# A change to a kernel

A Trainium2 kernel in raw Bass. Each change is traced through the code before it is run; then its result is given, and at the end why.

## The inputs

From the reference program:

~~~python
kernel_name = 'mk_gnn_resnorm_d4_gnn_r32_5c7e2c'
~~~

The reference program's inputs, by name, type and shape:

~~~text
x: float32 [3125, 96]
src: int32 [103125]
dst: int32 [103125]
edge_attr_96: float32 [103125, 96]
edge_weight: float32 [103125]
L0_gnn_weight: float32 [96, 96]
L0_gnn_bias: float32 [96]
L1_gnn_W1: float32 [96, 96]
L1_gnn_b1: float32 [96]
L1_gnn_W2: float32 [96, 96]
L1_gnn_b2: float32 [96]
L1_gnn_W3: float32 [96, 96]
L1_gnn_b3: float32 [96]
L2_gnn_W1: float32 [96, 96]
L2_gnn_b1: float32 [96]
L2_gnn_W2: float32 [96, 96]
L2_gnn_b2: float32 [96]
L2_gnn_gn1_w: float32 [96]
L2_gnn_gn1_b: float32 [96]
L2_gnn_gn1_a: float32 [96]
L2_gnn_gn2_w: float32 [96]
L2_gnn_gn2_b: float32 [96]
L2_gnn_gn2_a: float32 [96]
L3_gnn_Wq: float32 [96, 96]
L3_gnn_bq: float32 [96]
L3_gnn_Wk: float32 [96, 96]
L3_gnn_bk: float32 [96]
L3_gnn_We: float32 [96, 96]
L3_gnn_be: float32 [96]
L3_gnn_Wv: float32 [96, 96]
L3_gnn_bv: float32 [96]
~~~

## The kernel

This version passes the check below. Parts that the changes do not touch are left out, as marked.

~~~python
from contextlib import ExitStack
import numpy as np
import concourse.bass as bass
from concourse import mybir
F32 = mybir.dt.float32
BF16 = mybir.dt.bfloat16
I32 = mybir.dt.int32
ALU = mybir.AluOpType
ACT = mybir.ActivationFunctionType
AX = mybir.AxisListType
P = 128
HALF_P = P // 2
# ... lines 13 to 28 left out
ET = NG * G
# ... lines 30 to 45 left out
NQ = ET // Q4
SLOTS = 8
ROUNDS = NQ // SLOTS
# ... lines 49 to 54 left out
assert NG % 2 == 1 and NT % 5 == 0 and NQ - SLOTS * ROUNDS == 2 and CELLS < 1 << 24
# ... lines 56 to 86 left out
def reaches(step, n):
    return not isinstance(step, int) or step >= n
def later(i, s, n):
    return i + (s + n) // SLOTS, (s + n) % SLOTS
def build_adjacency(nc, key, dst_i, w_cols, src_flat, dst_flat, key_dram, dstf_dram, adj):
    ctx = ExitStack()
    with ctx:
# ... lines 94 to 106 left out
        before = mem.sb("before", [P, P], BF16)
# ... lines 108 to 131 left out
        def _(sp):
# ... lines 133 to 143 left out
            with sp.Fori(1, NG // 2) as i:
# ... lines 145 to 150 left out
        def _(act):
# ... lines 152 to 154 left out
            with act.Fori(0, NT) as t:
# ... lines 156 to 160 left out
        def _(pool):
# ... lines 162 to 180 left out
            with pool.Fori(0, NG // 2) as i:
# ... lines 182 to 186 left out
        def _(pe):
# ... lines 188 to 208 left out
            with pe.Fori(0, NG // 2) as i:
# ... lines 210 to 212 left out
        def _(dve):
# ... lines 214 to 267 left out
            with dve.Fori(0, NG // 2 - 1) as i:
# ... lines 269 to 297 left out
def first_pass(nc, x_nm, adj, adj_count, adj_weight, x, agg):
    ctx = ExitStack()
    with ctx:
# ... lines 301 to 323 left out
        def _(sp):
# ... lines 325 to 327 left out
            def store(t, s):
                sp.wait_ge(counts_ready, t + 1)
                sp.dma_start(count_rows[bass.ds(t, 1)].squeeze(0), count[:, s]).then_inc(stored[s], 16)
                sp.wait_ge(weights_ready, t + 1)
                sp.dma_start(weight_rows[bass.ds(t, 1)].squeeze(0), weight[:, s]).then_inc(stored[s], 16)
            load(0, 0)
            load(1, 1)
            with sp.Fori(0, NT // 2 - 1) as i:
                for s in range(2):
                    store(2 * i + s, s)
                    load(2 * i + s + 2, s)
            store(NT - 3, 0)
            load(NT - 1, 0)
            store(NT - 2, 1)
            store(NT - 1, 0)
# ... lines 343 to 345 left out
        def _(act):
# ... lines 347 to 356 left out
            with act.Fori(1, NT // 2) as i:
# ... lines 358 to 363 left out
        def _(pe):
# ... lines 365 to 375 left out
            with pe.Fori(1, NT // 2) as i:
# ... lines 377 to 380 left out
        def _(dve):
# ... lines 382 to 404 left out
            with dve.Fori(1, NT // 2) as i:
# ... lines 406 to 410 left out
def add_edges(nc, key, dst_f, ring_col, in_reach, parts, hi_f, strip, x_lanes, ident, ci, x, w_blocks, c_blocks, last_stored):
    ctx = ExitStack()
    with ctx:
# ... lines 414 to 463 left out
        def rounds(eng, body, apart):
# ... lines 465 to 467 left out
            if apart < LAST_ROUND:
                with eng.Fori(apart, LAST_ROUND) as r:
# ... lines 470 to 473 left out
        def is_last(g):
            return isinstance(g, int) and g == NG - 1
# ... lines 476 to 514 left out
        def _(act):
# ... lines 516 to 527 left out
            def convert(r, n):
                if n == 0:
                    act.wait_ge(block_done, r - 1)
                    if reaches(r, 3):
# ... lines 532 to 536 left out
            def body(r, batches):
                for k in batches:
                    g, s = 4 * r - 2 + k, k % 2
                    act.wait_ge(lo_ready, g + 1)
                    for j in range(G):
# ... lines 542 to 544 left out
                        if j % 2 == 1:
                            done.then_inc(parts_ready, 1)
                            u = 4 * k + j // 2
                            if u in CONVERT_AT and reaches(r, 2):
# ... lines 549 to 555 left out
        def _(pe):
# ... lines 557 to 564 left out
            def body(r, batches):
                for k in batches:
                    g, s = 4 * r - 2 + k, k % 2
                    at = spots(g)
                    for u in range(2):
                        q = 2 * g + u
                        pe.wait_ge(hot_ready, q + 1)
                        if reaches(q, 2):
# ... lines 573 to 576 left out
                        for m in range(Q4):
# ... lines 578 to 582 left out
                            last = nc.tensor.matmul(ps_odeg[:], hot_lo[s][:, 0, e, :], hot_hi[s][:, e, :],
                                                    start=isinstance(g, int) and g == 0 and e == 0, stop=is_last(g) and e == G - 1)
# ... lines 585 to 592 left out
        def _(dve):
# ... lines 594 to 636 left out
            def add(q, u, at):
                cells = strip[:, :, :, bass.ds(at, REACH)]
                if reaches(q, 1):
                    dve.wait_ge(added, q)
                dve.wait_ge(multiplied, q + 1)
                nc.vector.tensor_tensor(cells, cells, ps_four[u][:, :, 0:NT * REACH].rearrange("p c (t n) -> p c t n", n=REACH),
                                        ALU.add).then_inc(added, 1)
# ... lines 644 to 649 left out
            def body(r, batches):
                if r < 2:
                    dve.wait_ge(strip_clear, r + 1)
                if reaches(r, 3):
                    dve.wait_ge(heads_clear, 2 * (r - 2))
                    dve.wait_ge(overlap_clear, (r - 3) // SLOTS_B + 1)
                if reaches(r, 4):
                    dve.wait_ge(tails_clear, 2 * (r - 3))
                ats = columns(4 * r - 2 + batches[0], 2 * len(batches))
                for k in batches:
# ... lines 660 to 662 left out
                    closes = k == 0 and reaches(r, 2)
# ... lines 664 to 706 left out
            dve.wait_ge(added, NQ)
# ... lines 708 to 712 left out
def graph_layers(nc, w_blocks, c_blocks, weights, rows, columns, kvq_w, kvq_b, kv_dram, q3_dram, ident, ci, x, eps, last_stored):
# ... lines 714 to 720 left out
    with ctx:
# ... lines 722 to 896 left out
        def _(act):
# ... lines 898 to 911 left out
            def deviation(b):
                act.wait_ge(var_ready, b + 1)
                nc.scalar.activation(sd[:], mv[:, 1:2], ACT.Sqrt, bias=eps[:, 0:1]).then_inc(sd_ready, 1)
# ... lines 915 to 928 left out
            for k in range(PASSES):
                for b in range(NT):
# ... lines 931 to 939 left out
                    if k == 0:
                        if b > 0:
                            deviation(b - 1)
# ... lines 943 to 947 left out
                        if b == NT - 1:
                            deviation(b)
# ... lines 950 to 1114 left out
        def _(dve):
# ... lines 1116 to 1175 left out
            def normalise(j, n):
                b = j % NT
                a = y[j % 2]
                nc.vector.bn_stats(st[0:L], a[0:L])
                dve.drain()
                nc.vector.bn_aggr(mv[0:L], st[0:L])
                dve.drain()
                dve.sem_inc(var_ready, 1)
                dve.wait_ge(sd_ready, n + 1)
                nc.vector.reciprocal(sd[0:L], sd[0:L])
                dve.drain()
                nc.vector.tensor_scalar(x[0:L, b, :], a[0:L], mv[0:L, 0:1], sd[0:L], ALU.subtract, ALU.mult).then_inc(x_ready, 1)
            def finish(j):
# ... lines 1189 to 1191 left out
                if k == 0:
                    nc.vector.tensor_tensor(y[j % 2][0:L], out, x[0:L, b, :], ALU.add).then_inc(prod_read, 1)
                    dve.drain()
                    normalise(j, b)
# ... lines 1196 to 1203 left out
                normalise(j, NT + b)
# ... lines 1205 to 1441 left out
def convolutions(nc, adj_count, adj_weight, weights, rows, columns, ident, x, w_deg, eps):
    W_PASSES, C_PASSES = 3, 2
    SLOTS = PB
    NG_READY = NT // PB
    ctx = ExitStack()
    with ctx:
# ... lines 1448 to 1492 left out
        def _(sp):
# ... lines 1494 to 1504 left out
            for k in range(PASSES):
                with sp.Fori(1 if k == 0 else 0, NT // SLOTS) as i:
# ... lines 1507 to 1510 left out
        def _(act):
            act.wait_ge(dis_max, 1)
            nc.scalar.activation(dis[:], dis[:], ACT.Sqrt).then_inc(dis_sqrt, 1)
            for k in range(PASSES):
                def hand_over(i):
                    act.wait_ge(g_ready, NG_READY * k + i + 1)
                    for j in range(SLOTS):
                        if not (k == 0 and isinstance(i, int)):
# ... lines 1519 to 1521 left out
                with act.Fori(1, NT // SLOTS) as i:
# ... lines 1523 to 1537 left out
        def _(pe):
# ... lines 1539 to 1541 left out
            for k in range(PASSES):
# ... lines 1543 to 1548 left out
                with pe.Fori(0, NT // SLOTS) as i:
# ... lines 1550 to 1682 left out
def examine_edges(nc, src_i, dst_i, dst_cols, src_cols, dst_flat, w_cols, dstf_dram, key, dst_f, rel, minus_node, first_node,
                  in_reach, is_sorted, parts, hi_f, ring_col, strip, ident, eps):
    ctx = ExitStack()
    with ctx:
# ... lines 1687 to 1695 left out
        steps = mem.sb("steps", [P, NQ])
# ... lines 1697 to 1702 left out
        turn = mem.sb("turn", [1, NQ])
        start = mem.sb("start", [1, NQ])
# ... lines 1705 to 1787 left out
        def _(dve):
# ... lines 1789 to 1824 left out
            nc.vector.tensor_tensor(by_four(reach[:]), by_four(ps_first[:, 0:ET]), steps[:].unsqueeze(2).broadcast_to((P, NQ, Q4)), ALU.subtract)
            nc.vector.tensor_tensor(by_four(rel[:]), by_four(dst_f[:]), steps[:].unsqueeze(2).broadcast_to((P, NQ, Q4)), ALU.subtract)
# ... lines 1827 to 1884 left out
            for t in range(NT):
                if t == H:
                    last.then_inc(xT_ps, 1)
                    pe.wait_ge(xT_ready, 1)
                at = t % H * P
                last = nc.tensor.transpose(acc[0:D, at:at + P], x[:, t, :], ident[:])
            last.then_inc(xT_ps, 1)
            pe.wait_ge(xT_ready, 2)
            pe.wait_ge(ones_ready, 1)
            pe.wait_ge(loaded, 32)
            for t in range(NT):
                if t >= 4:
                    pe.wait_ge(kvq_read[t % 2], t // 2 - 1)
                at = (t % 4) * BANK
                nc.tensor.matmul(acc[:, at:at + 3 * D], xT[:, t * P:(t + 1) * P], wkvq[:], start=True, stop=True).then_inc(kvq_ps, 1)
        @block.vector
        def _(dve):
            nc.vector.memset(zero[:], 0.0)
            nc.vector.memset(xT[D:D + 1, :], 1.0).then_inc(ones_ready, 1)
            for t in range(1, NT, 2):
                dve.wait_ge(kvq_ps, t + 1)
                at = (t % 4) * BANK
                nc.vector.tensor_copy(kvq[:, t, :], acc[:, at:at + 3 * D]).then_inc(kvq_read[1], 1)
def attention_windowed(nc, attr_T, we, src_i, rel, minus_node, first_node, dstf_dram, kv_dram, q3_dram, ident, x, eps, out):
    ctx = ExitStack()
    with ctx:
        mem = Phase(nc, ctx, "attention_windowed")
        iota_i = mem.sb("viota_i", [P, SPAN_Q], I32)
        iota = mem.sb("viota", [P, SPAN_Q])
        wes = mem.sb("vwe", [D + 1, D])
        attr = mem.sb("vattr", [D + 1, SLOTS, Q4 * P])
        drow = mem.sb("vdrow", [Q_LANES, SLOTS, Q4 * P])
        q_rows = mem.sb("q_rows", [Q_LANES, SLOTS, D], BF16)
        hot = [mem.sb(f"hot{s}", [P, Q4, SPAN_Q]) for s in range(SLOTS)]
        hot_T = [mem.sb(f"hot_T{s}", [Q_LANES, Q4, P], BF16) for s in range(SLOTS)]
        far = [mem.sb(f"far{s}", [Q_LANES, Q4 * P]) for s in range(2)]
        one = mem.sb("one", [P, 1])
        src4 = [mem.sb(f"vsrc4_{s}", [P, Q4], I32) for s in range(SLOTS)]
        kv = [mem.sb(f"vkv{s}", [P, Q4, 2 * D]) for s in range(SLOTS)]
        prod = mem.sb("vprod", [P, Q4, D])
        score = mem.sb("vscore", [P, Q4, HEADS])
        msg = [mem.sb(f"vmsg{s}", [P, Q4, ROWW]) for s in range(SLOTS)]
        sums_T = mem.sb("sums_T", [ROWW, Q_ROWS])
        tile_T = mem.sb("tile_T", [ROWW, LANES])
        z = mem.sb("z", [P, HEADS])
        res = mem.sb("res", [P, D])
        st = mem.sb("st", [P, 6])
        mv = mem.sb("mv", [P, 2])
        sd = mem.sb("sd", [P, 1])
        ps_e = [mem.ps(f"vps_e{s}", [P, Q4, D]) for s in range(2)]
        ps_q = [mem.ps(f"vps_q{s}", [P, Q4, D]) for s in range(2)]
        ps_s = [mem.ps(f"vps_s{s}", [ROWW, SPAN_Q]) for s in range(2)]
        ps_o = mem.ps("vps_o", [P, BANK])
        idle = mem.sb("idle", [P, BANK], BF16)
        ps_idle = mem.ps("ps_idle", [P, BANK])
        loaded = mem.sem("loaded")
        iota_ready = mem.sem("iota_ready")
        ones_ready = mem.sem("ones_ready")
        one_ready = mem.sem("one_ready")
        idle_ready = mem.sem("idle_ready")
        edges_landed = [mem.sem(f"edges_landed{s}") for s in range(SLOTS)]
        src_ready = mem.sem("src_ready")
        kv_landed = [mem.sem(f"kv_landed{s}") for s in range(SLOTS)]
        hot_ready = mem.sem("hot_ready")
        far_ready = mem.sem("far_ready")
        hot_T_ready = mem.sem("hot_T_ready")
        eq_ready = mem.sem("eq_ready")
        clip_ready = mem.sem("clip_ready")
        exp_ready = mem.sem("exp_ready")
        msg_ready = mem.sem("msg_ready")
        sums_ready = mem.sem("sums_ready")
        sums_added = mem.sem("sums_added")
        turned_ps = mem.sem("turned_ps")
        turned_read = mem.sem("turned_read")
        tile_ready = mem.sem("tile_ready")
        var_ready = mem.sem("var_ready")
        sd_ready = mem.sem("sd_ready")
        out_ready = mem.sem("out_ready")
        out_stored = mem.sem("out_stored")
        past_waits = mem.sem("past_waits")
# ... lines 1965 to 1970 stand in the diff
            sp.dma_start(wes[:], we).then_inc(loaded, 16)
            sp.wait_ge(ones_ready, 1)
            q3_rows = q3_dram.rearrange("n (k c) -> (n k) c", k=QPARTS)
            def load(i, s):
                q = SLOTS * i + s
                if reaches(q, SLOTS):
                    sp.wait_ge(far_ready, q - SLOTS + 1)
                    sp.wait_ge(eq_ready, q - SLOTS + 1)
                sp.dma_start(attr[0:D, s, :], attr_T[:, bass.ds(q * (Q4 * P), Q4 * P)]).then_inc(edges_landed[s], 16)
                sp.dma_start(drow[:, s, :], dstf_dram[bass.ds(q * (Q4 * P), Q4 * P)].partition_broadcast(Q_LANES)).then_inc(edges_landed[s], 16)
                at = sp.value_load(first_node[0:1, bass.ds(q, 1)], min_val=0, max_val=N)
                sp.dma_start(q_rows[:, s, :], q3_rows[bass.ds(at * QPARTS, Q_LANES), :]).then_inc(edges_landed[s], 16)
            def store(t):
                sp.wait_ge(out_ready, t + 1)
                sp.dma_start(out[bass.ds(t * L, L), :], x[0:L, bass.ds(t, 1), :].squeeze(1)).then_inc(out_stored, 16)
            for i in range(3):
# ... lines 1987 to 1995 stand in the diff
                store(t)
            sp.wait_ge(out_stored, 16 * NT)
        @block.gpsimd
        def _(pool):
            nc.gpsimd.iota(iota_i[:], pattern=[[1, SPAN_Q]], base=0, channel_multiplier=0).then_inc(iota_ready, 1)
            def gather(i, s):
                q = SLOTS * i + s
                pool.wait_ge(src_ready, q + 1)
                if reaches(q, SLOTS):
                    pool.wait_ge(msg_ready, q - SLOTS + 1)
                pool.sem_inc(past_waits, 1)
                for k in range(Q4):
                    nc.gpsimd.indirect_dma_start(
                        out=kv[s][:, k, :], out_offset=None, in_=kv_dram,
                        in_offset=bass.IndirectOffsetOnAxis(ap=src4[s][:, k:k + 1], axis=0)).then_inc(kv_landed[s], 16)
            for s in range(SLOTS):
                gather(0, s)
            with pool.Fori(1, ROUNDS) as i:
                for s in range(SLOTS):
                    gather(i, s)
            for s in range(NQ - SLOTS * ROUNDS):
                gather(ROUNDS, s)
        @block.scalar
        def _(act):
            def indices(i, s):
                q = SLOTS * i + s
                if reaches(q, SLOTS):
                    act.wait_ge(kv_landed[s], 16 * Q4 * i)
                nc.scalar.activation(src4[s][:], src_i[:, bass.ds(q * Q4, Q4)], ACT.Copy).then_inc(src_ready, 1)
            def turned_hot(i, s):
                q = SLOTS * i + s
                act.wait_ge(edges_landed[s], 48 * (i + 1))
                nc.scalar.activation(far[s % 2][:], drow[:, s, :], ACT.Abs, bias=minus_node[0:Q_LANES, bass.ds(q, 1)]).then_inc(far_ready, 1)
                act.wait_ge(far_ready, q + 1)
                if reaches(q, SLOTS):
                    act.wait_ge(eq_ready, q - SLOTS + 1)
                nc.scalar.activation(hot_T[s][:].rearrange("p k e -> p (k e)"), far[s % 2][:], ACT.Relu, scale=-1.0,
                                     bias=one[0:Q_LANES]).then_inc(hot_T_ready, 1)
            def weigh(i, s):
                act.wait_ge(clip_ready, SLOTS * i + s + 1)
                nc.scalar.activation(msg[s][:, :, D:ROWW], score[:], ACT.Exp,
                                     scale=1.0 / float(np.sqrt(np.float32(HD)))).then_inc(exp_ready, 1)
            def deviation(t):
                act.wait_ge(var_ready, t + 1)
                nc.scalar.activation(sd[0:L], mv[0:L, 1:2], ACT.Sqrt, bias=eps[0:L, 0:1]).then_inc(sd_ready, 1)
            def take_tile(t, groups):
                act.wait_ge(sums_added, groups)
                if reaches(t, 1):
                    act.wait_ge(turned_ps, t)
                nc.scalar.activation(tile_T[:], sums_T[:, bass.ds(t * L, L)], ACT.Copy).then_inc(tile_ready, 1)
            for s in range(SLOTS):
                indices(0, s)
            act.wait_ge(one_ready, 1)
            turned_hot(0, 0)
            turned_hot(0, 1)
            for s in range(SLOTS):
# ... lines 2052 to 2078 stand in the diff
        def _(pe):
            pe.wait_ge(loaded, 16)
            def edges(i, s):
                q = SLOTS * i + s
                pe.wait_ge(edges_landed[s], 48 * (i + 1))
                pe.wait_ge(hot_T_ready, q + 1)
                if reaches(q, 2):
                    pe.wait_ge(clip_ready, q - 1)
                for k in range(Q4):
                    nc.tensor.matmul(ps_e[s % 2][:, k, :], attr[:, s, k * P:(k + 1) * P], wes[:], start=True, stop=True)
                for k in range(Q4):
                    last = nc.tensor.matmul(ps_q[s % 2][:, k, :], hot_T[s][:, k, :], q_rows[:, s, :], start=True, stop=True)
                last.then_inc(eq_ready, 1)
            def add_up(i, s):
                q = SLOTS * i + s
                pe.wait_ge(msg_ready, q + 1)
                pe.wait_ge(hot_ready, q + 1)
                if reaches(q, 2):
                    pe.wait_ge(sums_added, q - 1)
                for k in range(Q4):
                    last = nc.tensor.matmul(ps_s[s % 2][:], msg[s][:, k, :], hot[s][:, k, :], start=k == 0, stop=k == Q4 - 1)
                last.then_inc(sums_ready, 1)
            def turn_sums(t):
                pe.wait_ge(tile_ready, t + 1)
                if reaches(t, 1):
                    pe.wait_ge(turned_read, t)
                nc.tensor.transpose(ps_o[0:L, 0:ROWW], tile_T[:], ident[0:ROWW, 0:ROWW]).then_inc(turned_ps, 1)
            edges(0, 0)
            for s in range(SLOTS):
                edges(*later(0, s, 1))
                add_up(0, s)
            def keep_busy(n):
                for _ in range(n):
                    nc.tensor.matmul(ps_idle[:], idle[:, 0:P], idle[:], start=True, stop=True)
            def round_of(i):
# ... lines 2114 to 2120 stand in the diff
            pe.wait_ge(idle_ready, 1)
            round_of(1)
            with pe.Fori(2, ROUNDS) as i:
                round_of(i)
            for s in range(NQ - SLOTS * ROUNDS):
                if SLOTS * ROUNDS + s + 1 < NQ:
                    edges(ROUNDS, s + 1)
                add_up(ROUNDS, s)
            turn_sums(NT - 1)
        @block.vector
        def _(dve):
            nc.vector.memset(one[:], 1.0).then_inc(one_ready, 1)
            nc.vector.memset(idle[:], 0.0).then_inc(idle_ready, 1)
            nc.vector.memset(attr[D:D + 1, :, :], 1.0).then_inc(ones_ready, 1)
            nc.vector.memset(sums_T[:], 0.0)
            dve.wait_ge(iota_ready, 1)
            nc.vector.tensor_copy(iota[:], iota_i[:])
            dve.drain()
            def prepare(i, s):
                q = SLOTS * i + s
                if reaches(q, SLOTS):
                    dve.wait_ge(sums_ready, q - SLOTS + 1)
                nc.vector.tensor_tensor(hot[s][:], iota[:].unsqueeze(1).broadcast_to((P, Q4, SPAN_Q)),
                                        rel[:, bass.ds(q * Q4, Q4)].unsqueeze(2).broadcast_to((P, Q4, SPAN_Q)),
                                        ALU.is_equal).then_inc(hot_ready, 1)
            def attend(i, s):
                q = SLOTS * i + s
                dve.wait_ge(kv_landed[s], 16 * Q4 * (i + 1))
                dve.wait_ge(eq_ready, q + 1)
                nc.vector.tensor_tensor(prod[:], kv[s][:, :, 0:D], ps_q[s % 2][:], ALU.mult)
                dve.drain()
                nc.vector.tensor_tensor(prod[:], prod[:], ps_e[s % 2][:], ALU.mult)
                dve.drain()
                nc.vector.reduce_sum(score[:].rearrange("p k h -> p (k h)"), prod[:].rearrange("p k (h c) -> p (k h) c", c=HD), axis=AX.X)
                dve.drain()
                nc.vector.tensor_scalar(score[:], score[:], CLIP, -CLIP, ALU.min, ALU.max).then_inc(clip_ready, 1)
            def weigh(i, s):
                dve.wait_ge(exp_ready, SLOTS * i + s + 1)
                nc.vector.tensor_tensor(msg[s][:, :, 0:D].rearrange("p k (h c) -> p k h c", c=HD),
                                        kv[s][:, :, D:2 * D].rearrange("p k (h c) -> p k h c", c=HD),
                                        msg[s][:, :, D:ROWW].unsqueeze(3).broadcast_to((P, Q4, HEADS, HD)),
                                        ALU.mult).then_inc(msg_ready, 1)
            def add(i, s):
                q = SLOTS * i + s
                at = dve.value_load(first_node[0:1, bass.ds(q, 1)], min_val=0, max_val=N)
                dve.wait_ge(sums_ready, q + 1)
                nc.vector.tensor_tensor(sums_T[:, bass.ds(at, SPAN_Q)], sums_T[:, bass.ds(at, SPAN_Q)], ps_s[s % 2][:], ALU.add).then_inc(sums_added, 1)
            def divide(t):
                dve.wait_ge(turned_ps, t + 1)
                nc.vector.tensor_scalar(z[0:L], ps_o[0:L, D:ROWW], 1e-6, None, ALU.add)
                dve.drain()
                nc.vector.reciprocal(z[0:L], z[0:L])
                dve.drain()
                nc.vector.tensor_tensor(res[0:L].rearrange("p (h c) -> p h c", c=HD), ps_o[0:L, 0:D].rearrange("p (h c) -> p h c", c=HD),
                                        z[0:L].unsqueeze(2).broadcast_to((L, HEADS, HD)), ALU.mult).then_inc(turned_read, 1)
                dve.wait_ge(turned_read, t + 1)
                nc.vector.tensor_tensor(res[0:L], x[0:L, bass.ds(t, 1), :].squeeze(1), res[0:L], ALU.add)
                dve.drain()
                nc.vector.bn_stats(st[0:L], res[0:L])
            def variance(t):
                dve.drain()
                nc.vector.bn_aggr(mv[0:L], st[0:L]).then_inc(var_ready, 1)
            def normalise(t):
                dve.wait_ge(sd_ready, t + 1)
# ... lines 2185 to 2215 stand in the diff
    with ctx:
        mem = Phase(nc, ctx, "attention_general")
        dstf = mem.sb("adstf", [P, ET])
        dst_off = mem.sb("adst_off", [P, ET])
        dump_i = mem.sb("adump_i", [P, 1], I32)
        dump = mem.sb("adump", [P, 1])
        before = mem.sb("abefore", [P, P])
        zero = mem.sb("azero", [P, 26 * ROWW])
        wes = mem.sb("awe", [D + 1, D])
        attr = mem.sb("attr", [D + 1, 2, Q4 * P])
        drow = mem.sb("drow", [P, 2, Q4 * P])
        eq = mem.sb("aeq", [P, 2, Q4, P])
        eqb = mem.sb("aeqb", [P, Q4, P])
        earlier = mem.sb("aearlier", [P, Q4])
        first_off = mem.sb("afirst_off", [P, Q4])
        src4 = [mem.sb(f"src4_{s}", [P, Q4], I32) for s in range(2)]
        dst4 = [mem.sb(f"dst4_{s}", [P, Q4], I32) for s in range(2)]
        row4 = [mem.sb(f"row4_{s}", [P, Q4], I32) for s in range(2)]
        kv = [mem.sb(f"kv{s}", [P, Q4, 2 * D]) for s in range(2)]
        qg = [mem.sb(f"qg{s}", [P, Q4, D]) for s in range(2)]
        prod = mem.sb("prod", [P, Q4, D])
        score = mem.sb("score", [P, Q4, HEADS])
        msg = [mem.sb(f"msg{s}", [P, Q4, ROWW]) for s in range(2)]
        pay = [mem.sb(f"apay{s}", [P, Q4, ROWW]) for s in range(2)]
        other = mem.sb("other", [P, NT, ROWW])
        ps_e = [mem.ps(f"ps_e{s}", [P, Q4, D]) for s in range(2)]
        ps_m = [mem.ps(f"ps_m{s}", [P, Q4, ROWW]) for s in range(2)]
        loaded = mem.sem("loaded")
        consts_ready = mem.sem("consts_ready")
        zero_ready = mem.sem("zero_ready")
        zeroed = mem.sem("zeroed")
        attr_ones = mem.sem("attr_ones")
        edges_landed = [mem.sem(f"edges_landed{s}") for s in range(2)]
        kv_landed = [mem.sem(f"kv_landed{s}") for s in range(2)]
        prep_ready = mem.sem("prep_ready")
        e_ready = mem.sem("e_ready")
        clip_ready = mem.sem("clip_ready")
        exp_ready = mem.sem("exp_ready")
        msg_ready = mem.sem("msg_ready")
        sums_ready = mem.sem("sums_ready")
        pay_ready = mem.sem("pay_ready")
        row_landed = [mem.sem(f"arow_landed{k}") for k in range(Q4)]
        sums_back = mem.sem("sums_back")
        past_waits = mem.sem("past_waits")
        block = ctx.enter_context(nc.Block())
        CLIP = 5.0 * float(np.sqrt(np.float32(HD)))
        @block.sync
        def _(sp):
            sp.dma_start(wes[:], we).then_inc(loaded, 16)
            sp.wait_ge(attr_ones, 1)
            def load(q, s, first=False):
                if not first:
                    sp.wait_ge(prep_ready, q - 1)
                    sp.wait_ge(e_ready, q - 1)
                sp.dma_start(attr[0:D, s, :], attr_T[:, bass.ds(q * (Q4 * P), Q4 * P)]).then_inc(edges_landed[s], 16)
                sp.dma_start(drow[:, s, :], dstf_dram[bass.ds(q * (Q4 * P), Q4 * P)].partition_broadcast(P)).then_inc(edges_landed[s], 16)
            load(0, 0, True)
            load(1, 1, True)
            with sp.Fori(1, NQ // 2) as i:
                for s in range(2):
                    load(2 * i + s, s)
            for k in range(Q4):
                sp.wait_ge(row_landed[k], 16 * NQ)
            for tile, sums in ((total, sums_dram[0]), (other, sums_dram[1])):
                sp.dma_start(tile[:], sums[0:NPAD, :].rearrange("(t p) c -> p t c", p=P)).then_inc(sums_back, 16)
        @block.gpsimd
        def _(pool):
            nc.gpsimd.iota(dump_i[:], pattern=[[1, 1]], base=NPAD, channel_multiplier=1)
            nc.gpsimd.memset(before[:], 1.0)
            pool.drain()
            nc.gpsimd.affine_select(out=before[:], in_=before[:], compare_op=ALU.is_gt, fill=0.0, base=0,
                                    pattern=[[-1, P]], channel_multiplier=1).then_inc(consts_ready, 1)
            pool.wait_ge(zeroed, 16 * NACC)
            last_node = pool.to_reg(NPAD - 1)
            last_row = pool.to_reg(ACC_ROWS - 1)
            def gather(q, s, k):
                nc.gpsimd.indirect_dma_start(
                    out=kv[s][:, k, :], out_offset=None, in_=kv_dram,
                    in_offset=bass.IndirectOffsetOnAxis(ap=src4[s][:, k:k + 1], axis=0),
                    bounds_check=last_node, oob_is_err=True).then_inc(kv_landed[s], 16)
# ... lines 2296 to 2299 left out
            def scatter(q, s, k):
                if k >= NACC:
                    pool.wait_ge(row_landed[k - NACC], 16 * (q + 1))
                elif not isinstance(q, int) or q > 0:
# ... lines 2304 to 2309 left out
            def step(q, s, first=False):
# ... lines 2311 to 2314 left out
                for k in range(Q4):
                    gather(q, s, k)
                    if not isinstance(q, int) or q > 0:
# ... lines 2318 to 2320 left out
            step(0, 0, True)
            step(1, 1, True)
            with pool.Fori(1, NQ // 2) as i:
                for s in range(2):
                    step(2 * i + s, s)
            pool.wait_ge(pay_ready, NQ)
            for k in range(Q4):
                scatter(NQ - 1, 1, k)
        @block.scalar
        def _(act):
# ... lines 2331 to 2333 left out
            def step(q, s, first=False):
# ... lines 2335 to 2341 left out
            step(0, 0, True)
            step(1, 1, True)
            with act.Fori(1, NQ // 2) as i:
                for s in range(2):
                    step(2 * i + s, s)
        @block.tensor
        def _(pe):
# ... lines 2349 to 2368 left out
            with pe.Fori(1, NQ // 2 - 1) as i:
# ... lines 2370 to 2373 left out
            edges(NQ - 1, 1, NQ // 2 - 1)
            add_up(NQ - 2, 0)
            add_up(NQ - 1, 1)
        @block.vector
        def _(dve):
# ... lines 2379 to 2424 left out
            with dve.Fori(1, NQ // 2 - 1) as i:
# ... lines 2426 to 2429 left out
            prepare(NQ - 1, 1, NQ // 2 - 1)
            attend(NQ - 2, 0, NQ // 2 - 1)
            attend(NQ - 1, 1, NQ // 2 - 1)
# ... lines 2433 to 2472 left out
def build(nc, a):
# ... lines 2474 to 2487 left out
    with (
# ... lines 2489 to 2493 left out
        nc.sbuf_tensor("minus_node", [P, NQ], F32) as minus_node,
        nc.sbuf_tensor("first_node", [1, NQ], I32) as first_node,
# ... lines 2496 to 2502 left out
    ):
# ... lines 2504 to 2506 left out
        ring_col = until_added.enter_context(nc.sbuf_tensor("ring_col", [1, NQ], I32))
# ... lines 2508 to 2572 left out
~~~

## The check

Each version is built for the chip and then run in the instruction-level simulator with its race detector on. The run must end, and the outputs must be finite and agree with the reference within bounds. A version can fail by a data race, a semaphore race, a deadlock, NaN or inf, wrong values, a read of memory that it has not written, or a refusal by the build. The simulator fills memory that was never written with NaN and refuses most reads of bytes that still belong to an earlier tile.

## Change 1, to the kernel above

~~~diff
--- before.py
+++ after.py
@@ -1965,6 +1965,7 @@
         block = ctx.enter_context(nc.Block())
         L = LANES
         HALF_SLOTS = SLOTS // 2
+        TURN_AT = HALF_SLOTS + 2
         CLIP = 5.0 * float(np.sqrt(np.float32(HD)))
         @block.sync
         def _(sp):
@@ -1987,9 +1988,9 @@
                 for s in range(SLOTS):
                     load(i, s)
             with sp.Fori(3, ROUNDS) as i:
-                store(i - 3)
                 for s in range(SLOTS):
                     load(i, s)
+                store(i - 3)
             for s in range(NQ - SLOTS * ROUNDS):
                 load(ROUNDS, s)
             for t in range(ROUNDS - 3, NT):
@@ -2052,27 +2053,24 @@
                 weigh(0, s)
                 indices(1, s)
                 turned_hot(*later(0, s, 2))
-            with act.Fori(1, ROUNDS - 1) as i:
+            def round_of(i):
                 for s in range(SLOTS):
                     weigh(i, s)
-                    indices(i + 1, s)
-                    if s == HALF_SLOTS:
+                    if not isinstance(i, int) or SLOTS * (i + 1) + s < NQ:
+                        indices(i + 1, s)
+                    if s == TURN_AT - 1:
                         take_tile(i - 1, SLOTS * i + HALF_SLOTS)
-                    if s == SLOTS - 1:
-                        deviation(i - 1)
-                    turned_hot(*later(i, s, 2))
-            for s in range(SLOTS):
-                weigh(ROUNDS - 1, s)
-                if SLOTS * ROUNDS + s < NQ:
-                    indices(ROUNDS, s)
-                if s == HALF_SLOTS:
-                    take_tile(ROUNDS - 2, SLOTS * (ROUNDS - 1) + HALF_SLOTS)
-                if s == SLOTS - 1:
-                    deviation(ROUNDS - 2)
-                if SLOTS * (ROUNDS - 1) + s + 2 < NQ:
-                    turned_hot(*later(ROUNDS - 1, s, 2))
+                    if s == 0 and reaches(i, 2):
+                        deviation(i - 2)
+                    if not isinstance(i, int) or SLOTS * i + s + 2 < NQ:
+                        turned_hot(*later(i, s, 2))
+            round_of(1)
+            with act.Fori(2, ROUNDS - 1) as i:
+                round_of(i)
+            round_of(ROUNDS - 1)
             for s in range(NQ - SLOTS * ROUNDS):
                 weigh(ROUNDS, s)
+            deviation(ROUNDS - 2)
             take_tile(NT - 1, NQ)
             deviation(NT - 1)
         @block.tensor
@@ -2114,7 +2112,7 @@
                 for s in range(SLOTS):
                     edges(*later(i, s, 1))
                     keep_busy(4)
-                    if s == HALF_SLOTS + 1:
+                    if s == TURN_AT:
                         turn_sums(i - 1)
                     add_up(i, s)
                     keep_busy(4)
@@ -2185,31 +2183,38 @@
                 nc.vector.reciprocal(sd[0:L], sd[0:L])
                 dve.drain()
                 nc.vector.tensor_scalar(x[0:L, bass.ds(t, 1), :].squeeze(1), res[0:L], mv[0:L, 0:1], sd[0:L], ALU.subtract, ALU.mult).then_inc(out_ready, 1)
-            out_steps = (divide, variance, normalise)
             prepare(0, 0)
             prepare(0, 1)
             for s in range(SLOTS):
                 attend(0, s)
                 prepare(*later(0, s, 2))
-                if s > 0:
-                    add(0, s - 1)
+                if s > 1:
+                    add(0, s - 2)
                 weigh(0, s)
             def round_of(i):
                 for s in range(SLOTS):
                     attend(i, s)
                     prepare(*later(i, s, 2))
-                    add(*later(i, s, -1))
+                    add(*later(i, s, -2))
                     weigh(i, s)
-                    if s >= HALF_SLOTS + 1:
-                        out_steps[s - HALF_SLOTS - 1](i - 1)
-            with dve.Fori(1, ROUNDS) as i:
+                    if s == 1 and reaches(i, 2):
+                        normalise(i - 2)
+                    if s == TURN_AT:
+                        divide(i - 1)
+                    if s == TURN_AT + 1:
+                        variance(i - 1)
+            round_of(1)
+            with dve.Fori(2, ROUNDS) as i:
                 round_of(i)
             for s in range(NQ - SLOTS * ROUNDS):
                 attend(ROUNDS, s)
-                add(*later(ROUNDS, s, -1))
+                add(*later(ROUNDS, s, -2))
                 weigh(ROUNDS, s)
-            add(*later(ROUNDS, NQ - SLOTS * ROUNDS, -1))
-            for step in out_steps:
+            normalise(ROUNDS - 2)
+            for s in range(2):
+                add(*later(ROUNDS, NQ - SLOTS * ROUNDS, s - 2))
+                dve.drain()
+            for step in (divide, variance, normalise):
                 step(NT - 1)
 def attention_general(nc, attr_T, we, src_i, dst_i, dstf_dram, kv_dram, q_dram, sums_dram, total):
     ctx = ExitStack()
~~~

### Trace

1. The hunks, in order.
 - New name `TURN_AT = HALF_SLOTS + 2`, which is 6, since `SLOTS` is 8 and `HALF_SLOTS` is 4.
 - SP: `store(i - 3)` moves behind the eight loads of its trip (`x`, `out_ready`, `out_stored`).
 - ACT: a shared `round_of`. `take_tile` moves from s = 4 to s = 5; `deviation(i - 1)` at s = 7 becomes `deviation(i - 2)` at s = 0 of the next round, with `deviation(ROUNDS - 2)` in the tail (`tile_T`, `sums_T`, `sd`, `mv`).
 - PE: `turn_sums` moves from s = 5 to s = 6 (`ps_o`).
 - DVE: `add` lags by two groups instead of one (`ps_s`, `sums_T`). `divide` goes to s = 6, `variance` to s = 7, `normalise(i - 2)` to s = 1. Round 1 is unrolled, and the tail is rewritten.

2. Indices of `add`. `later(i, s, -2)` at s = 0 gives (i-1, 6), at s = 1 (i-1, 7), at s = 2 (i, 0). Round 0 adds groups 0 to 5; round 1 adds 6 to 13; round ROUNDS-1 ends with 8·ROUNDS-3. The tail loop adds 8·ROUNDS-2 and 8·ROUNDS-1. The last loop calls `later(ROUNDS, 2, s - 2)`, giving slots 0 and 1 of ROUNDS. With `NQ - SLOTS * ROUNDS == 2` every group is added exactly once and `sums_added` reaches NQ.

3. Does the lag of two lock against PE? `add_up(q)` waits `sums_added >= q - 1`, meaning `add(q - 2)`. DVE step q runs `attend(q)`, `prepare(q + 2)`, `add(q - 2)`, `weigh(q)`. `add_up(q)` also needs `msg_ready` q+1 from that same `weigh(q)`, which follows `add(q - 2)`, so its sum wait is met by then. `add(q - 2)` needs `add_up(q - 2)`, whose message came two DVE steps earlier. The bank `ps_s[q % 2]` is free because `add(q - 2)` has signalled completion. No cycle arises.

4. Slot reuse under the slower `add`. `prepare(q + 2)` waits `sums_ready >= q - 5`, so `add_up(q - 6)`, the previous reader of that `hot` slot, has completed. `msg[s]` has no direct wait in ACT `weigh(q)`: it waits `clip_ready` q+1, which comes from `attend(q)`. That follows DVE step q-1, where `add(q - 3)` waited for `sums_ready` q-2. The old reader is `add_up(q - 8)`, well inside that.

5. Read-modify-write of `sums_T`: can two overlapping adds meet on DVE unordered? The Trainium skill says the flush after a Vector operation does not make a same-engine read-after-write safe. Between loop adds stand the `dve.drain()` lines of `attend`. Between add(8·ROUNDS-1) and add(8·ROUNDS) stands `normalise(ROUNDS - 2)`, whose `reciprocal` is followed by `dve.drain()`. Between the last two adds stands the new `dve.drain()`. All are fenced.

6. `take_tile(i - 1, 8i + 4)` on ACT, now at s = 5. It needs `add(8i + 3)`, which DVE does in step 8i+5 ahead of `weigh(8i + 5)`. That add needs `attend(8i + 5)`, hence `edges(8i + 5)` in PE step 8i+4, hence `hot_T_ready` from `turned_hot(8i + 5)` at ACT s = 3. All lie earlier. Left at s = 4 it would have blocked `turned_hot(8i + 6)`, but neither that nor anything later is needed for the add.

7. Could a later add write columns that `take_tile` is reading? The waited count, 8i+4, is unchanged. Before, DVE step 5 could do add(8i+4) during the copy; its `weigh(5)` and the next attend needed ACT work behind the copy. Now `add(8i + 4)` sits in DVE step 6, before `weigh(6)`, which needs ACT `weigh(6)` behind `take_tile`. Again only group 8i+4 can coincide. Whether its window touches tile i-1 depends on the data and on the selecting code, which is left out; the change does not widen that set.

8. PE and `ps_o`. At s = 6 PE runs `edges(8i + 7)`, which waits for `turned_hot(8i + 7)` at ACT s = 5, directly after `take_tile`; then `turn_sums(i - 1)` waits `tile_ready` i, posted there. It also waits `turned_read >= i - 1`, from `divide(i - 2)` a round earlier. DVE `weigh(8i + 6)` depends on ACT only, so `divide(i - 1)` after it finds the transpose coming. `add_up(8i + 6)` stands behind the transpose, but `divide` does not need it. `tile_T` is rewritten only after `turned_ps >= t`.

9. Deviation and normalise. `variance(i - 1)` at round i, s = 7 begins with a drain, so `st` from `divide` at s = 6 is settled. `deviation(i - 2)` at ACT round i, s = 0 waits `var_ready` i-1, posted at s = 7 of round i-1. `normalise(i - 2)` at DVE s = 1 follows `weigh(i, 1)`, whose ACT side follows the deviation. Round 1 skips both through `reaches(1, 2)`. Rounds 2 to ROUNDS-1 give deviations 0 to ROUNDS-3, the tail gives ROUNDS-2 and NT-1; DVE matches them one for one (the old loops already imply NT = ROUNDS).

10. Is `res`, `mv` or `sd` overwritten while the delayed `normalise` still needs it? `divide(i - 1)` writes `res` at s = 6, five steps after `normalise(i - 2)`, with attend drains between. `bn_aggr` into `mv` is at s = 7 behind a drain. ACT writes `sd` for t only after `var_ready` t+1, which follows `normalise(t - 1)` and drains. In the tail `normalise(ROUNDS - 2)` precedes the drained adds and `divide(NT - 1)`. These single buffers stay ordered.

11. Tail across engines. DVE `normalise(ROUNDS - 2)` waits for ACT `deviation(ROUNDS - 2)`, behind ACT `weigh(ROUNDS, 1)`, whose clip DVE has already posted. ACT then waits `sums_added >= NQ`, met by the last two adds. Those need `add_up(NQ - 2)` and `add_up(NQ - 1)`; the latter waits `sums_added >= NQ - 2`, met in the tail loop. PE `turn_sums(NT - 1)` follows. This ends.

12. SP. `store(i - 3)` needs `normalise(i - 3)` at DVE round i-1, s = 1. The loads before it, up to `load(i, 7)`, wait for `eq_ready` of group 8(i-1)+7, and nothing they need depends on the store. The next loads serve round i+1, later than the awaited normalise. Stores 0 to ROUNDS-4 run in the loop, ROUNDS-3 to NT-1 after.

13. ACT indices. In `round_of(ROUNDS - 1)`, `indices(ROUNDS, s)` runs for s = 0 and 1 only; `turned_hot` reaches (ROUNDS, 1). Symbolic trips end at ROUNDS-2 and load at most round ROUNDS-1. `take_tile(0, 12)` now has an integer t and omits a wait for `turned_ps >= 0`, which never held anything. No new operand kind or buffer appears.

14. Weighing. The riskiest new accesses are the two back-to-back adds into `sums_T` at the end, closed by the `dve.drain()` between them, and `mv`/`sd`/`res` carried over a round boundary, closed by `dve.wait_ge(sd_ready, t + 1)` and the drain in `variance`. No deadlock or race was found in the printed lines, so the version is expected to pass.

Verdict before the run: it passes the check (chance of passing: 90 in 100).

### Result

The version passed the check. It also gave the right result on a Trainium2 chip.

## Why change 1 passed

A near version failed with a data race:

~~~text
RaceCondition: Single-core race (core 0)
READ(attention_windowed_sums_T) without proper synchronization with prior op WRITE(attention_windowed_sums_T) which is DVE instruction #3286, but this READ is only synchronized with DVE instructions through #3284.
Prior Instruction I-16632 : DVE TensorTensor out=[dt.float32@attention_windowed_sums_T_set:R[DVE_tmp_16635][[3328, 104], [1, 32]]] in=[dt.float32@attention_windowed_sums_T_set:R[DVE_tmp_16635][[3328, 104], [1, 32]], dt.float32@attention_windowed_vps_s0_set:[[32, 104], [1, 32]]] op=AluOpType.add  update:S[attention_windowed_sums_added]++1
[cut]
~~~

From that version to this one:

~~~diff
--- before.py
+++ after.py
@@ -2214,4 +2214,5 @@
             for s in range(2):
                 add(*later(ROUNDS, NQ - SLOTS * ROUNDS, s - 2))
+                dve.drain()
             for step in (divide, variance, normalise):
                 step(NT - 1)
~~~

The last two adds are the place where the pipelining could most easily break. `add` updates `sums_T` in place at a column read from `first_node`, and lagging it by two groups leaves both final adds to a tail loop, back to back on the Vector engine.

The second add waits for `sums_ready`, but that does not cover the first add. Of the sums, PE's `add_up(NQ - 1)` waits only for `sums_added >= NQ - 2`, which `add(NQ - 3)` already meets; its `msg_ready` and `hot_ready` are posted by Vector operations ahead of both final adds. So only the `dve.drain()` inside `for s in range(2):` orders the two.

The near version lacks exactly that line. Its message blames a READ of `attention_windowed_sums_T` against DVE #3286, a TensorTensor add of `[1, 32]` columns that reads `attention_windowed_vps_s0`; the READ was synchronised only through #3284. Slot 0 fits the first tail add, group `8·ROUNDS`. The printed part does not name the reader, but the code leaves only the second tail add: the other later reader, ACT's last `take_tile`, waits for `sums_added >= NQ`, which includes the first add.

The deciding rule, from the Trainium skill's Vector engine page: the flush after a Vector operation does not make a same-engine read-after-write safe. The message agrees.

Elsewhere drains separate the adds: `attend` has three, and `normalise(ROUNDS - 2)` drains after its `reciprocal`. In the kernel before the change, the add inside the tail loop likewise follows `attend` drains. The single add after that loop has no drain before it; its order comes through `weigh(ROUNDS, 1)`, which follows the earlier add and posts the `msg_ready` that `add_up(NQ - 1)` needs before it posts `sums_ready`.

The trace in hindsight. The forecast was right. Step 5 decided it: it asked about overlapping adds on one engine and closed the last pair with the new `dve.drain()`, the very line whose absence the near version's message punishes. Step 11's count also holds: `add_up(NQ - 1)` needs `NQ - 2` adds, so it gives no order between the final two. Step 7 leaves one doubt resting on left-out code that picks `first_node`: whether group 8i+4 can touch tile i-1's columns. The pass, in the simulator and on the chip, shows no harm in those runs; no other inputs are shown.

To carry over. When software pipelining delays an in-place Vector accumulation, look at the tail, where delayed updates come back to back without the loop body's drains, and check that a drain or a wait that covers the earlier update, directly or through another engine, separates each pair.
